# A change to a kernel

A Trainium2 kernel in raw Bass. Each change is traced through the code before it is run; then its result is given, and at the end why.

## The inputs

From the reference program:

~~~python
kernel_name = 'mk_flamingo_gated_d2_seqx_r8_9a86ac'
~~~

The reference program's inputs, by name, type and shape:

~~~text
x: float32 [4, 256, 256]
ctx_512: float32 [4, 256, 64]
g_xattn: float32 [2]
g_ffn: float32 [2]
L0_xattn_W0: float32 [8, 64, 32]
L0_xattn_a_self0: float32 [8, 32]
L0_xattn_a_neigh0: float32 [8, 32]
L0_xattn_b0: float32 [8, 32]
L0_xattn_W1: float32 [8, 256, 32]
L0_xattn_a_self1: float32 [8, 32]
L0_xattn_a_neigh1: float32 [8, 32]
L0_xattn_b1: float32 [8, 32]
L0_ffn_gate_w: float32 [704, 256]
L0_ffn_up_w: float32 [704, 256]
L0_ffn_down_w: float32 [256, 704]
L0_ffn_gate_s: float32 [704]
L0_ffn_up_s: float32 [704]
L0_ffn_down_s: float32 [256]
L1_xattn_Wq: float32 [64, 64]
L1_xattn_Wk: float32 [64, 64]
L1_xattn_gamma_raw: float32 []
L1_ffn_gate_w: float32 [8, 256]
L1_ffn_w1: float32 [8, 512, 256]
L1_ffn_w2: float32 [8, 256, 512]
L1_ffn_w3: float32 [8, 512, 256]
~~~

## The kernel

This version passes the check below. Parts that the changes do not touch are left out, as marked.

~~~python
from contextlib import ExitStack
import concourse.bass as bass
from concourse import mybir
F32, I32, U32 = mybir.dt.float32, mybir.dt.int32, mybir.dt.uint32
ALU = mybir.AluOpType
ACT = mybir.ActivationFunctionType
AX = mybir.AxisListType
P = 128
B, N, C = 4, 256, 256
T = B * N // P
D = 64
H, FO = 8, 32
WX = H * FO + 2 * H
INTER = 704
IT = -(-INTER // P)
E, F = 8, 512
# ... lines 17 to 23 left out
HT = T // 2
HN = HT * P
EPS = 1e-5
BIG = 1e10
LEAD, ULPS, LOGIT = 2e4, 2.0 ** -21, 2000.0
def rows(ap):
# ... lines 30 to 32 left out
    flat = ap if len(ap.shape) == 1 else ap.rearrange("a b -> (a b)")
    return flat.rearrange("(a n) -> a n", a=1).to_broadcast([P, n])
def build(nc, x_in, ctx_in, ctxT_in, g_xattn, g_ffn, gamma, w0_in, w0T_in, b0_in, w1_in, w1T_in, a_in, b1_in,
          gw_in, uw_in, dw_in, gs_in, us_in, ds_in, wq_in, wk_in, rg_in, e1_in, e3_in, e2_in,
          out, force_general=False):
    xn3_dram = nc.dram_tensor("xn3_rows", [B * N, C], F32, kind="Internal").ap()
    ctx = ExitStack()
    with ctx:
        def sb(name, shape, dt=F32):
            return ctx.enter_context(nc.sbuf_tensor(name, shape, dt))
        def sem(name):
            return ctx.enter_context(nc.semaphore(name))
        PS = ctx.enter_context(nc.psum_tensor("PS", [P, 8, 512], F32))
        ident = sb("ident", [P, P])
        ones = sb("ones", [P, P])
        before = sb("before", [P, P])
# ... lines 49 to 54 left out
        x = sb("x", [P, T, C])
        ctx_s = sb("ctx_s", [P, T, D])
        ctxT = sb("ctxT", [D, B * N])
        w0x = sb("w0x", [D, WX])
        w1x = sb("w1x", [P, 2, WX])
        b0 = sb("b0", [P, 2])
        b1 = sb("b1", [P, C])
        gates = sb("gates", [P, 5])
        tg = sb("tg", [P, 5])
        cc = sb("cc", [P, 4])
        e1 = sb("e1", [P, E * 1024])
        e3 = sb("e3", [P, E * 1024])
        e2 = sb("e2", [P, E * 1024])
        gw = e1[:, 5 * 1024:5 * 1024 + 2 * INTER].rearrange("p (k n) -> p k n", k=2)
        uw = e3[:, 5 * 1024:5 * 1024 + 2 * INTER].rearrange("p (k n) -> p k n", k=2)
        dw = e2[:, 5 * 1024:5 * 1024 + IT * C].rearrange("p (k n) -> p k n", k=IT)
        gs = sb("gs", [P, IT])
        us = sb("us", [P, IT])
        hgs = sb("hgs", [P, IT])
        cgu = sb("cgu", [P, IT])
        dsr = sb("dsr", [P, C])
        wq = sb("wq", [D, D])
# ... lines 77 to 90 stand in the diff
        xnT = sb("xnT", [P, 2, 2, HN])
        th = sb("th", [P, 2, F])
        wbuf = sb("wbuf", [P, 2, F])
        hT = sb("hT", [P, IT, HN])
# ... lines 95 to 100 stand in the diff
        a2 = sb("a2", [P, T, N])
        top8 = sb("top8", [P, 2, 8])
        rs = sb("rs", [P, 3, HT])
        stat = sb("stat", [P, HT, 6])
        mv = sb("mv", [P, HT, 2])
# ... lines 106 to 124 stand in the diff
        idxf = sb("idxf", [P, T, 2])
        O = sb("O", [P, 2, T, E])
        Os = sb("Os", [P, T, E])
        Dk = sb("Dk", [P, 2, T, E])
# ... lines 129 to 179 left out
        sim_copied = sem("sim_copied")
# ... lines 181 to 190 left out
        hotT_done = sem("hotT_done")
        hotT_copied = sem("hotT_copied")
        g0_done = sem("g0_done")
        g0_copied = sem("g0_copied")
        h0_done = sem("h0_done")
        h0_exp = sem("h0_exp")
        h0_ready = sem("h0_ready")
        feat_done = sem("feat_done")
        feat_copied = sem("feat_copied")
        out1_done = sem("out1_done")
        out1_read = sem("out1_read")
        out1_exp = sem("out1_exp")
        good_ready = sem("good_ready")
        graph_over = sem("graph_over")
        bad_counted = sem("bad_counted")
        flag_ready = sem("flag_ready")
# ... lines 207 to 241 left out
        hhT_copied = sem("hhT_copied")
        y_done = sem("y_done")
        y_scaled = sem("y_scaled")
# ... lines 245 to 261 stand in the diff
        BATCH_STEPS = PRE_STEPS + MID_STEPS + POST_STEPS + 2 * H * HEAD_STEPS
        block = ctx.enter_context(nc.Block())
        @block.sync
        def _(sp):
            xv = x_in.rearrange("(t p) c -> p t c", p=P)
            sp.dma_start(x[:, 0:HT, :], xv[:, 0:HT, :]).then_inc(x_loaded[0], 16)
            sp.dma_start(ctxT[:, :], ctxT_in).then_inc(qk_loaded, 16)
            sp.dma_start(ctx_s[:, :, :], ctx_in.rearrange("(t p) d -> p t d", p=P)).then_inc(ctx_loaded, 16)
            sp.dma_start(w0x[:, 0:H * FO], w0_in).then_inc(gat_loaded, 16)
            sp.dma_start(w1x[:, :, 0:H * FO], w1_in.rearrange("(k p) n -> p k n", p=P)).then_inc(gat_loaded, 16)
            sp.dma_start(b0[:, :], b0_in).then_inc(gat_loaded, 16)
            sp.dma_start(b1[:, :], rows(b1_in)).then_inc(gat_loaded, 16)
# ... lines 274 to 281 left out
            sp.dma_start(dw[0:INTER - full * P, full, :], dw_in[full * P:INTER, :]).then_inc(ffn_loaded, 16)
            sp.dma_start(dsr[:, :], rows(ds_in)).then_inc(ffn_loaded, 16)
            sp.dma_start(rg[:, :, :], rg_in.rearrange("(k p) n -> p k n", p=P)).then_inc(router_loaded, 16)
# ... lines 285 to 294 stand in the diff
                    load_expert(5)
                    load_expert(6)
                sp.wait_ge(x3_ready, h + 1)
                sp.dma_start(out.rearrange("(t p) c -> p t c", p=P)[:, h * HT:(h + 1) * HT, :],
                             xr[:, h * HT:(h + 1) * HT, :]).then_inc(out_stored, 16)
# ... lines 300 to 305 left out
        def _(pool):
            done = [0]
            def own(ins):
                done[0] += 1
                ins.then_inc(pool_done, 1)
                pool.wait_ge(pool_done, done[0])
            pool.memset(ones[:, :], 1.0).then_inc(consts, 1)
            pool.memset(nhalf[:, :], -0.5).then_inc(consts, 1)
            pool.memset(one8[:, :], 1.0).then_inc(consts, 1)
            own(pool.memset(ident[:, :], 0.0))
            pool.affine_select(out=ident[:, :], in_=ident[:, :], compare_op=ALU.not_equal, fill=1.0,
                               base=0, pattern=[[-1, P]], channel_multiplier=1).then_inc(consts, 1)
            own(pool.memset(before[:, :], 1.0))
            pool.affine_select(out=before[:, :], in_=before[:, :], compare_op=ALU.is_gt, fill=0.0,
# ... lines 320 to 326 left out
            pool.memset(zc[:, 0:2 * C], 0.0).then_inc(consts, 1)
# ... lines 328 to 331 left out
            def gather(j, q):
                pool.tensor_copy(gidx[q][:, :], idsu[:, bass.ds(j, 1)]).then_inc(gidx_set, 1)
# ... lines 334 to 339 left out
            def scatter(j, q):
                pool.tensor_copy(sidx[q][:, :], idsu[:, bass.ds(j, 1)]).then_inc(sidx_set, 1)
# ... lines 342 to 344 left out
                pool.indirect_dma_start(
                    out=out, out_offset=bass.IndirectOffsetOnAxis(ap=sidx[q][:, 0:1], axis=0),
                    in_=yv[q], in_offset=None,
                    bounds_check=bound, oob_is_err=False, compute_op=ALU.add).then_inc(scattered[q], 16)
# ... lines 349 to 378 left out
        def _(act):
            copy = ACT.Copy
# ... lines 381 to 385 left out
            act.dma_start(avec, a_in.rearrange("l (k p) n -> p l k n", p=P)).then_inc(logits_loaded, 16)
            act.dma_start(w0T, w0T_in.rearrange("(k p) n -> p k n", p=P)).then_inc(logits_loaded, 16)
            act.dma_start(w1T, w1T_in.rearrange("(k p) n -> p k n", p=P)).then_inc(logits_loaded, 16)
            act.wait_ge(gates_loaded, 48)
            act.activation(tg[:, 0:4], gates[:, 0:4], ACT.Tanh)
            act.activation(tg[:, 4:5], gates[:, 4:5], ACT.Tanh, scale=0.5).then_inc(gates_tanh, 1)
            def sims(h):
                for q in range(2):
                    act.wait_ge(qk_done, q + 1)
                    act.activation(qk[0:D, q * 512:(q + 1) * 512].rearrange("p (a n) -> p a n", a=1),
                                   PS[0:D, q:q + 1, :], copy).then_inc(qk_copied, 1)
                for q in range(2):
                    act.wait_ge(qk_done, q + 3)
                    act.activation(zb[0:D, q * 512:(q + 1) * 512], PS[0:D, 2 + q, :], copy).then_inc(qk_copied, 1)
                for q in range(4):
                    act.wait_ge(sim_done, q + 1)
                    act.activation(sim[:, 2 * q:2 * q + 2, :], PS[:, q, :].rearrange("p (a n) -> p a n", a=2),
                                   copy, scale=1.0 / 16.0).then_inc(sim_copied, 1)
# ... lines 404 to 414 stand in the diff
                act.activation(a2[:, :, :], sim[:, :, :], ACT.Tanh, scale=0.5).then_inc(act_done, 1)
                act.wait_ge(act_done, 1)
                act.activation(a2[:, :, :], a2[:, :, :], copy, bias=1.0).then_inc(sig_ready, 1)
# ... lines 418 to 447 stand in the diff
                    start = b * BATCH_STEPS + 1
                    for at in (PRE_STEPS, PRE_STEPS + H * HEAD_STEPS + MID_STEPS):
                        with act.Fori(0, H) as hd:
                            act.wait_ge(sem_g, start + hd * HEAD_STEPS + (at + 6))
                            act.activation(gEa[:, 0, :], gEb[:, 0, :], ACT.Exp, bias=gnm[:, 0:1],
                                           accum_out=gsum[:, 0:1])
                            act.activation(gEa[:, 1, :], gEb[:, 1, :], ACT.Exp, bias=gnm[:, 1:2],
                                           accum_out=gsum[:, 1:2]).then_inc(sem_g, 1)
                        act.wait_ge(sem_g, start + (at + H * HEAD_STEPS + 2))
                        act.activation(gEb[:, :, :], gEa[:, :, :], ACT.Exp).then_inc(sem_g, 1)
                act.wait_ge(sem_g, 1 + 2 * BATCH_STEPS)
            def graph_check(h):
                act.wait_ge(flag_ready, h + 1)
                r = act.value_load(flag[0:1, h:h + 1], min_val=0, max_val=1)
                with act.If(r):
                    general_path(h)
            def transposed(n):
                act.wait_ge(xnT_done, n + 1)
                if n >= 2:
                    act.wait_ge(ffn_u_done, IT * (n - 1))
                act.activation(xnT[:, n % 2, :, :], PS[:, 6:8, :], copy).then_inc(xnT_copied, 1)
            def ffn_norm(h):
                transposed(XT["ffn", h])
            def ffn_up(h, it):
# ... lines 472 to 478 left out
                act.activation(th[0:M, n % 2, :], PS[0:M, n % 2, :], ACT.Tanh,
                               scale=hgs[0:M, it:it + 1]).then_inc(ffn_tanh, 1)
            def router(h):
                transposed(XT["moe", h])
            steps = dict(sims=sims, logits=logits, sigmoids=sigmoids, graph_hot=graph_hot, graph_first=graph_first,
                         graph_hidden=graph_hidden, graph_feat=graph_feat, graph_out=graph_out,
                         graph_check=graph_check, ffn_norm=ffn_norm, ffn_up=ffn_up, router=router)
# ... lines 486 to 492 left out
            def copy_xgT(j, q):
                act.wait_ge(xgT_done, j + 1)
                act.activation(xgT[q], PS[:, 4, q * 256:(q + 1) * 256].rearrange("p (k n) -> p k n", k=2),
                               copy).then_inc(xgT_copied, 1)
# ... lines 497 to 499 left out
            def copy_hhT(j, q):
                act.wait_ge(hhT_done, j + 1)
                act.activation(hhT[q], PS[:, 5, :], copy).then_inc(hhT_copied, 1)
            def scale_y(j, q):
                act.wait_ge(y_done, j + 1)
                act.activation(yv[q], PS[:, 6 + q, 0:C], copy,
                               scale=coef[:, bass.ds(j, 1)]).then_inc(y_scaled, 1)
# ... lines 507 to 529 left out
        def _(dve):
            done = [0]
            def own(ins):
                done[0] += 1
                ins.then_inc(dve_done, 1)
                dve.wait_ge(dve_done, done[0])
# ... lines 536 to 541 left out
            def stats(src, n):
                for i in range(HT):
                    ins = dve.bn_stats(stat[:, i, :], src[:, i, :])
                own(ins)
                for i in range(HT):
                    ins = dve.bn_aggr(mv[:, i, :], stat[:, i, :])
                own(ins)
                dve.tensor_scalar(veps[:, :], mv[:, :, 1], EPS, None, ALU.add).then_inc(var_ready, 1)
                if n:
                    search(1)
                dve.wait_ge(rstd_ready, n + 1)
            def half(t, h):
                return t[:, h * HT:(h + 1) * HT, :]
            def thresholds():
                k = (TOPK - 1) % 8
                for t in range(0, T, 2):
                    removed = [None, None]
                    for r in range(ROUNDS):
# ... lines 560 to 565 left out
                        for q in range(2):
# ... lines 567 to 571 left out
                            else:
                                dve.scalar_tensor_tensor(out=a2[:, t + q, :], in0=sim[:, t + q, :],
                                                         scalar=top8[:, q, k:k + 1], in1=a2[:, t + q, :],
                                                         op0=ALU.is_ge, op1=ALU.mult).then_inc(a2_ready, 1)
# ... lines 576 to 578 left out
            def search(n):
                for _ in range(n):
                    if rounds_done[0] < ROUNDS * T // 2:
                        if rounds_done[0] == 0:
                            dve.wait_ge(sig_ready, 1)
                        if rounds_done[0] and rounds_done[0] % ROUNDS == 0:
                            dve.wait_ge(a2_ready, 2 * (rounds_done[0] // ROUNDS))
                        next(searching)
                        rounds_done[0] += 1
            def graph_hot(h):
                if h == 0:
                    dve.wait_ge(consts, CONSTS)
# ... lines 591 to 614 stand in the diff
                dve.wait_ge(gates_tanh, 1)
                own(dve.tensor_scalar(cc[:, 0:1], tg[:, 4:5], 0.5, 0.5, ALU.mult, ALU.add))
                own(dve.tensor_scalar(cc[:, 1:2], cc[:, 0:1], -1.0, 1.0, ALU.mult, ALU.add))
                own(dve.tensor_tensor(cc[:, 2:3], cc[:, 1:2], tg[:, 1:2], ALU.mult))
                own(dve.tensor_scalar(cc[:, 3:4], cc[:, 0:1], tg[:, 1:2], 0.25, ALU.mult, ALU.mult))
                dve.wait_ge(ffn_loaded, 16 * 7)
                own(dve.tensor_scalar(hgs[:, :], gs[:, :], 0.5, None, ALU.mult))
                own(dve.tensor_tensor(cgu[:, :], hgs[:, :], us[:, :], ALU.mult))
# ... lines 623 to 634 stand in the diff
                dve.wait_ge(st0_copied, 1)
                n = HT * 2 * H
                own(dve.scalar_tensor_tensor(out=gsm[:, 0:n].rearrange("p (t n) -> p t n", t=HT),
# ... lines 638 to 656 stand in the diff
                g = general[h]
                dve.memset(gnm[:, :], 0.0).then_inc(g, 1)
                def step(at, ins):
                    ins.then_inc(g, 1)
                def heads(start, at, b):
                    with dve.Fori(0, H) as hd:
                        k = start + hd * HEAD_STEPS + at
                        dve.wait_ge(g, k)
                        for m in range(2):
                            ins = dve.tensor_scalar(gD[:, m, :], ident[:, :],
                                                    gfeat[:, m, bass.ds(hd + (H * FO + H), 1)], None, ALU.mult)
                        ins.then_inc(g, 1)
                        dve.wait_ge(g, k + 2)
                        for m in range(2):
                            ins = dve.tensor_scalar(gEa[:, m, :], PS[:, 6, 0:N],
                                                    gfeat[:, m, bass.ds(hd + H * FO, 1)], None, ALU.add)
                        ins.then_inc(g, 1)
                        dve.wait_ge(g, k + 3)
                        dve.scalar_tensor_tensor(out=gEb[:, :, :], in0=gEa[:, :, :], scalar=0.2, in1=gEa[:, :, :],
                                                 op0=ALU.mult, op1=ALU.max).then_inc(g, 1)
# ... lines 677 to 683 stand in the diff
                        dve.wait_ge(g, k + 7)
                        dve.reciprocal(grs[:, :], gsum[:, :]).then_inc(g, 1)
                        dve.wait_ge(g, k + 9)
                        dve.tensor_copy(gEb[:, :, :], PS[:, 7, :].rearrange("p (a b) -> p a b", a=2)).then_inc(g, 1)
                        dve.wait_ge(g, k + 11)
                        for m in range(2):
                            ins = dve.tensor_scalar(gout[:, m, bass.ds(hd * FO, FO)],
                                                    PS[:, 6, m * FO:(m + 1) * FO], grs[:, m:m + 1], None, ALU.mult)
                        ins.then_inc(g, 1)
                with dve.Fori(0, 2) as b:
                    start = b * BATCH_STEPS + 1
                    dve.wait_ge(g, start)
                    dve.tensor_copy(gctxT[:, :], ctxT[:, bass.ds(b * N + h * HN, N)]).then_inc(g, 1)
                    dve.wait_ge(g, start + 2)
                    dve.tensor_copy(gfeat[:, :, :], PS[:, 6:8, 0:WX]).then_inc(g, 1)
                    heads(start, PRE_STEPS, b)
                    k = start + (PRE_STEPS + H * HEAD_STEPS)
                    dve.wait_ge(g, k + 1)
                    for m in range(2):
                        ins = dve.tensor_scalar(gEa[:, m, :], PS[:, 6, m * N:(m + 1) * N], b0[:, m:m + 1], 0.0,
                                                ALU.add, ALU.min)
                    ins.then_inc(g, 1)
                    dve.wait_ge(g, k + 3)
                    dve.tensor_scalar(gEa[:, :, :], gEb[:, :, :], -1.0, None, ALU.add).then_inc(g, 1)
                    dve.wait_ge(g, k + 4)
                    for m in range(2):
                        ins = dve.scalar_tensor_tensor(out=gout[:, m, :], in0=PS[:, 6, m * N:(m + 1) * N],
                                                       scalar=b0[:, m:m + 1], in1=gEa[:, m, :],
                                                       op0=ALU.add, op1=ALU.max)
                    ins.then_inc(g, 1)
                    dve.wait_ge(g, k + 6)
                    dve.tensor_copy(gfeat[:, :, :], PS[:, 6:8, 0:WX]).then_inc(g, 1)
                    heads(start, PRE_STEPS + H * HEAD_STEPS + MID_STEPS, b)
                    k = start + (PRE_STEPS + 2 * H * HEAD_STEPS + MID_STEPS)
                    dve.wait_ge(g, k)
                    dve.tensor_tensor(gout[:, :, :], gout[:, :, :], b1[:, :].unsqueeze(1).to_broadcast([P, 2, C]),
                                      ALU.add).then_inc(g, 1)
                    dve.wait_ge(g, k + 1)
                    dve.tensor_scalar(gEa[:, :, :], gout[:, :, :], 0.0, None, ALU.min).then_inc(g, 1)
# ... lines 723 to 734 stand in the diff
                    general_path(h)
                add_graph(h)
            def normalise(h, n):
                stats(half(xr, h), n)
                for i in range(HT):
                    ins = dve.tensor_scalar(xn[:, i, :], xr[:, h * HT + i, :], mv[:, i, 0:1], rstd[:, i:i + 1],
                                            ALU.subtract, ALU.mult)
                return ins
            def ffn_norm(h):
                if h == 1:
                    dve.wait_ge(xnT_done, 1)
                normalise(h, LN["ffn", h]).then_inc(xn_ready, 1)
            def ffn_up(h, it):
                n = h * IT + it
                M = min(P, INTER - it * P)
                dve.wait_ge(ffn_tanh, n + 1)
                own(dve.scalar_tensor_tensor(out=wbuf[0:M, n % 2, :], in0=th[0:M, n % 2, :], scalar=1.0,
                                             in1=PS[0:M, n % 2, :], op0=ALU.add, op1=ALU.mult))
                dve.wait_ge(ffn_u_done, n + 1)
                if h == 1:
                    dve.wait_ge(down_done, 1)
                dve.scalar_tensor_tensor(out=hT[0:M, it, :], in0=wbuf[0:M, n % 2, :], scalar=cgu[0:M, it:it + 1],
                                         in1=PS[0:M, 2 + n % 2, :], op0=ALU.mult, op1=ALU.mult)\
# ... lines 758 to 769 stand in the diff
                stats(half(xr, h), LN["attn", h])
                own(dve.tensor_scalar(rs[:, 0, :], rstd[:, :], cc[:, 2:3], None, ALU.mult))
                own(dve.scalar_tensor_tensor(out=rs[:, 1, :], in0=mv[:, :, 0], scalar=-1.0, in1=rs[:, 0, :],
                                             op0=ALU.mult, op1=ALU.mult))
                own(dve.tensor_scalar(rs[:, 2, :], rs[:, 0, :], 1.0, None, ALU.add))
                for i in range(HT):
                    ins = dve.tensor_scalar(xr[:, h * HT + i, :], xr[:, h * HT + i, :], rs[:, 2, i:i + 1],
                                            rs[:, 1, i:i + 1], ALU.mult, ALU.add)
                own(ins)
                dve.wait_ge(a2T_done, h + 1)
                xh = half(xr, h).rearrange("p t c -> p (t c)")
                dve.scalar_tensor_tensor(out=xh, in0=PS[:, 6:8, :].rearrange("p b c -> p (b c)"),
                                         scalar=cc[:, 3:4], in1=xh, op0=ALU.mult, op1=ALU.add)\
                   .then_inc(x3_ready, 1)
                dve.wait_ge(x3_ready, h + 1)
            def router(h):
# ... lines 786 to 790 left out
                normalise(h, LN["moe", h]).then_inc(xn_ready, 1)
                dve.wait_ge(scores_done, h + 1)
                dve.tensor_copy(half(sc, h), PS[:, 6, 0:HT * E].rearrange("p (t e) -> p t e", t=HT))\
                   .then_inc(scores_read, 1)
                dve.wait_ge(scores_read, h + 1)
                for t in range(h * HT, (h + 1) * HT):
                    ins = dve.max(out=mx8[:, t, :], in_=sc[:, t, :])
                own(ins)
                for t in range(h * HT, (h + 1) * HT):
                    ins = dve.max_index(out=ix8[:, t, :], in_max=mx8[:, t, :], in_values=sc[:, t, :])
                own(ins)
            FILL = {}
            steps = dict(graph_hot=graph_hot, graph_hidden=graph_hidden,
                         graph_feat=graph_feat, graph_out=graph_out, graph_check=graph_check,
                         ffn_norm=ffn_norm, ffn_up=ffn_up, ffn_down=ffn_down, attn=attn, router=router)
            for stage in SCHEDULE:
                name, *at = stage
                if name in steps:
                    steps[name](*at)
                search(FILL.get(stage, 0))
# ... lines 811 to 815 left out
            dve.tensor_tensor(Os[:, :, :], O[:, 0], O[:, 1], ALU.add).then_inc(onehots_ready, 1)
            for k in range(2):
                own(dve.tensor_tensor(Dk[:, k], mx8[:, :, k].unsqueeze(2).to_broadcast([P, T, E]), sc[:, :, :],
                                      ALU.subtract))
# ... lines 820 to 822 left out
            own(dve.scalar_tensor_tensor(out=ab[:, :, :], in0=sc[:, :, :], scalar=-1.0, in1=sc[:, :, :],
                                         op0=ALU.mult, op1=ALU.max))
# ... lines 825 to 847 left out
            dve.tensor_scalar(eoff[:, :], eblk[:, :], float(E - 1), 1024.0, ALU.min, ALU.mult).then_inc(eoff_ready, 1)
# ... lines 849 to 873 left out
            dve.tensor_tensor(idsu[:, :], PS[:, 6, NL:2 * NL], lst[:, :], ALU.add).then_inc(list_ready, 1)
            def gate(j, me):
                dve.wait_ge(silu_tanh, j + 1)
                dve.scalar_tensor_tensor(out=wbuf[:, me, :], in0=th[:, me, :], scalar=1.0, in1=PS[:, me, :],
                                         op0=ALU.add, op1=ALU.mult).then_inc(w_ready, 1)
                dve.wait_ge(w_ready, j + 1)
                dve.wait_ge(up3_done, j + 1)
                dve.tensor_tensor(hh[me], wbuf[:, me, :], PS[:, 2 + me, :], ALU.mult).then_inc(gated, 1)
# ... lines 882 to 892 left out
        def _(pe):
            def sims(h):
                pe.wait_ge(qk_loaded, 48)
                for n, w in ((0, wq), (1, wk)):
                    for q in range(2):
                        pe.matmul(PS[0:D, 2 * n + q, :], w[:, :], ctxT[:, q * 512:(q + 1) * 512],
                                  start=True, stop=True).then_inc(qk_done, 1)
                pe.wait_ge(qk_copied, 4)
                for t in range(T):
                    b = t // 2
                    mm = pe.matmul(PS[:, t // 2, (t % 2) * N:(t % 2 + 1) * N], qk[0:D, t * P:(t + 1) * P],
                                   zb[0:D, b * N:(b + 1) * N], start=True, stop=True)
                    if t % 2:
# ... lines 906 to 921 stand in the diff
                for b in range(2):
# ... lines 923 to 943 stand in the diff
                for i in range(HT):
# ... lines 945 to 951 stand in the diff
                pe.wait_ge(feat_copied, HT * (h + 1))
# ... lines 953 to 961 stand in the diff
                g = general[h]
                def heads(start, at):
                    with pe.Fori(0, H) as hd:
                        k = start + hd * HEAD_STEPS + at
                        pe.wait_ge(g, k + 1)
                        for m in range(2):
                            mm = pe.matmul(PS[:, 6, m * P:(m + 1) * P], ones[:, :], gD[:, m, :], start=True, stop=True)
                        mm.then_inc(g, 1)
                        pe.wait_ge(g, k + 8)
                        for m in range(2):
                            for n in range(2):
                                mm = pe.transpose(PS[:, 7, m * 256 + n * P:m * 256 + (n + 1) * P],
                                                  gEa[:, n, m * P:(m + 1) * P], ident[:, :])
                        mm.then_inc(g, 1)
                        pe.wait_ge(g, k + 10)
                        for n in range(2):
                            for m in range(2):
                                mm = pe.matmul(PS[:, 6, n * FO:(n + 1) * FO], gEb[:, m, n * P:(n + 1) * P],
                                               gfeat[:, m, bass.ds(hd * FO, FO)], start=(m == 0), stop=(m == 1))
                        mm.then_inc(g, 1)
                with pe.Fori(0, 2) as b:
                    start = b * BATCH_STEPS + 1
                    pe.wait_ge(g, start + 1)
                    for m in range(2):
                        mm = pe.matmul(PS[:, 6 + m, 0:WX], gctxT[:, m * P:(m + 1) * P], w0x[:, :],
# ... lines 987 to 989 left out
                    k = start + (PRE_STEPS + H * HEAD_STEPS)
                    pe.wait_ge(g, k)
                    for m in range(2):
                        for n in range(2):
                            mm = pe.transpose(PS[:, 6, m * 256 + n * P:m * 256 + (n + 1) * P],
                                              gout[:, n, m * P:(m + 1) * P], ident[:, :])
                    mm.then_inc(g, 1)
                    pe.wait_ge(g, k + 5)
                    for m in range(2):
                        for kk in range(2):
                            mm = pe.matmul(PS[:, 6 + m, 0:WX], gout[:, kk, m * P:(m + 1) * P], w1x[:, kk, :],
                                           start=(kk == 0), stop=(kk == 1))
                    mm.then_inc(g, 1)
                    heads(start, PRE_STEPS + H * HEAD_STEPS + MID_STEPS)
# ... lines 1004 to 1010 stand in the diff
                    general_path(h)
            def turn_tokens(n):
                pe.wait_ge(xn_ready, n + 1)
                for i in range(HT):
                    for k in range(2):
                        mm = pe.transpose(PS[:, 6 + k, i * P:(i + 1) * P], xn[:, i, k * P:(k + 1) * P], ident[:, :])
                mm.then_inc(xnT_done, 1)
            def ffn_norm(h):
                turn_tokens(XT["ffn", h])
                pe.wait_ge(xnT_copied, XT["ffn", h] + 1)
                if h == 0:
                    pe.wait_ge(ffn_loaded, 16 * 7)
                    pe.wait_ge(sim_copied, 4)
            def ffn_up(h, it):
                n = h * IT + it
                M = min(P, INTER - it * P)
                if n >= 2:
                    pe.wait_ge(ffn_h_ready, n - 1)
                for w, bank, ready in ((gw, n % 2, ffn_g_done), (uw, 2 + n % 2, ffn_u_done)):
                    for k in range(2):
                        mm = pe.matmul(PS[0:M, bank, :], w[:, k, it * P:it * P + M], xnT[:, h, k, :],
                                       start=(k == 0), stop=(k == 1))
                    mm.then_inc(ready, 1)
            def ffn_down(h):
                pe.wait_ge(ffn_h_ready, IT * (h + 1))
# ... lines 1036 to 1044 left out
            def attn(h):
# ... lines 1046 to 1058 left out
            def router(h):
# ... lines 1060 to 1067 left out
            steps = dict(sims=sims, logits=logits, graph_hot=graph_hot, graph_first=graph_first,
                         graph_hidden=graph_hidden, graph_feat=graph_feat, graph_out=graph_out,
                         graph_check=graph_check, ffn_norm=ffn_norm, ffn_up=ffn_up, ffn_down=ffn_down, attn=attn,
                         router=router)
# ... lines 1072 to 1092 left out
            pe.matmul(PS[:, 7, 0:1], ones[:, :], one8[:, 0:1], start=True, stop=True).then_inc(list_done, 1)
# ... lines 1094 to 1123 left out
            at = expert(0)
# ... lines 1125 to 1128 left out
            def pair(i, first=False):
                for q in range(2):
                    j = i * 2 + (1 + q)
                    me, other = (q + 1) % 2, q
                    at = expert(j)
# ... lines 1134 to 1197 left out
~~~

## The check

Each version is built for the chip and then run in the instruction-level simulator with its race detector on. The run must end, and the outputs must be finite and agree with the reference within bounds. A version can fail by a data race, a semaphore race, a deadlock, NaN or inf, wrong values, a read of memory that it has not written, or a refusal by the build. The simulator fills memory that was never written with NaN and refuses most reads of bytes that still belong to an earlier tile. The race detector takes semaphore waits and drains, with what follows from them, as order. Queue order serves between TensorE's matmuls and transposes, except in the row-tile case below; on another engine it does not order a compute instruction's write after an earlier compute instruction's read, whatever the distance. It also counts as data races, when nothing orders them, two engines on one PSUM bank and 32-partition quadrant, reads included; two matmuls from different row tiles of one tiling mode into one bank and quadrant; and two Pool instructions in which different Q7 cores both read or both write the same 16 partitions, the cores being counted from each operand's start partition. A wait on an engine's compute instruction covers its earlier compute instructions. Most reads of SBUF or PSUM bytes last written under another tensor's name are refused, padding included.

## Change 1, to the kernel above

~~~diff
--- before.py
+++ after.py
@@ -77,14 +77,14 @@
         wk = sb("wk", [D, D])
         rg = sb("rg", [P, 2, E])
         xr = x
-        mask = e1[:, 7 * 1024:8 * 1024].rearrange("p (t c) -> p t c", t=HT)
-        hot = e3[:, 7 * 1024:8 * 1024].rearrange("p (t c) -> p t c", t=HT)
-        hotT = e2[:, 7 * 1024:8 * 1024].rearrange("p (b m c) -> p b m c", b=2, m=2)
-        g0T = sb("g0T", [D, HN])
-        h0T = sb("h0T", [P, 2, HN])
-        feat = sb("feat", [P, HT, WX])
+        at = (7 * 1024, 3 * 1024)
+        mask = [e1[:, a:a + 1024].rearrange("p (t c) -> p t c", t=HT) for a in at]
+        hot = [e3[:, a:a + 1024].rearrange("p (t c) -> p t c", t=HT) for a in at]
+        hotT = [e2[:, a:a + 1024].rearrange("p (b m c) -> p b m c", b=2, m=2) for a in at]
+        g0T = [sb("g0T", [D, HN]), e3[0:D, 4 * 1024:4 * 1024 + HN]]
+        h0T = [sb("h0T", [P, 2, HN]), e2[:, 4 * 1024:5 * 1024].rearrange("p (k n) -> p k n", k=2)]
+        feat = [sb("feat", [P, HT, WX]), sb("feat1", [P, HT, WX])]
         st0 = sb("st0", [P, T, 2 * H])
-        za = sb("za", [P, HT * C])
         zb = sb("zb", [P, HT * C])
         zc = sb("zc", [P, HT * C])
         xn = sb("xn", [P, HT, C])
@@ -95,6 +95,7 @@
         w0T = wbuf[:, 0, 0:2 * D].rearrange("p (k n) -> p k n", k=2)
         avec = wbuf[:, 0, 2 * D:2 * D + 4 * 2 * H].rearrange("p (l k n) -> p l k n", l=2, k=2)
         w1T = wbuf[:, 1, :].rearrange("p (k n) -> p k n", k=2)
+        z = [zb, zc]
         qk = zc
         sim = sb("sim", [P, T, N])
         work = sb("work", [P, 2, N])
@@ -106,19 +107,20 @@
         veps = sb("veps", [P, HT])
         rstd = sb("rstd", [P, HT])
         top = sb("top", [P, HT, 8])
-        good = sb("good", [P, HT + 2 * HT * 2 * H])
+        lead = sb("lead", [P, 2, HT])
+        good = sb("good", [P, 2, HT + 2 * HT * 2 * H])
         gsm = sb("gsm", [P, 2 * HT * 2 * H])
-        gmin = sb("gmin", [P, 2])
+        gmin = sb("gmin", [P, 2, 2])
         flag = sb("flag", [P, 2], I32)
         gctxT = sb("gctxT", [D, N])
-        gfeat = feat[:, 0:2, :]
+        gfeat = feat[0][:, 0:2, :]
         gD = sb("gD", [P, 2, P])
-        gEa = h0T[:, 0, :].rearrange("p (a n) -> p a n", a=2)
-        gEb = h0T[:, 1, :].rearrange("p (a n) -> p a n", a=2)
+        gEa = h0T[0][:, 0, :].rearrange("p (a n) -> p a n", a=2)
+        gEb = h0T[0][:, 1, :].rearrange("p (a n) -> p a n", a=2)
         gnm = sb("gnm", [P, 2])
         gsum = sb("gsum", [P, 2])
         grs = sb("grs", [P, 2])
-        gout = feat[:, 2:4, 0:C]
+        gout = feat[0][:, 2:4, 0:C]
         sc = sb("sc", [P, T, E])
         mx8 = sb("mx8", [P, T, 8])
         ix8 = sb("ix8", [P, T, 8], U32)
@@ -245,17 +247,17 @@
         sidx_set = sem("sidx_set")
         scattered = [sem(f"scattered{q}") for q in range(2)]
         CONSTS = 11
-        LN = {("graph", 0): 0, ("ffn", 0): 1, ("graph", 1): 2, ("ffn", 1): 3,
+        BANK = (6, 4)
+        LN = {("graph", 0): 0, ("graph", 1): 1, ("ffn", 0): 2, ("ffn", 1): 3,
               ("attn", 0): 4, ("moe", 0): 5, ("attn", 1): 6, ("moe", 1): 7}
         XT = {("ffn", 0): 0, ("ffn", 1): 1, ("moe", 0): 2, ("moe", 1): 3}
-        SCHEDULE = ([("sims", 0), ("logits", 0), ("graph_hot", 0), ("graph_first", 0), ("graph_hidden", 0),
-                     ("graph_feat", 0), ("sigmoids", 0),
-                     ("graph_out", 0), ("graph_check", 0), ("ffn_norm", 0)]
-                    + [s for it, g in enumerate(["graph_hot", "graph_first", "graph_hidden", "graph_feat",
-                                                 "graph_out", "graph_check"])
-                       for s in [("ffn_up", 0, it), (g, 1)]]
-                    + [("ffn_down", 0), ("ffn_norm", 1), ("ffn_up", 1, 0), ("ffn_up", 1, 1),
-                       ("attn", 0), ("ffn_up", 1, 2), ("ffn_up", 1, 3), ("router", 0),
+        SCHEDULE = ([("sims", 0), ("graph_hot", 0), ("graph_first", 0), ("logits", 0), ("graph_hot", 1),
+                     ("graph_hidden", 0), ("graph_first", 1), ("graph_feat", 0), ("graph_hidden", 1),
+                     ("graph_out", 0), ("graph_feat", 1), ("sigmoids", 0), ("graph_check", 0), ("graph_out", 1),
+                     ("ffn_norm", 0), ("graph_check", 1)]
+                    + [("ffn_up", 0, it) for it in range(2)] + [("ffn_norm", 1)]
+                    + [("ffn_up", 0, it) for it in range(2, IT)] + [("ffn_down", 0), ("ffn_up", 1, 0),
+                       ("ffn_up", 1, 1), ("ffn_up", 1, 2), ("attn", 0), ("ffn_up", 1, 3), ("router", 0),
                        ("ffn_up", 1, 4), ("ffn_up", 1, 5), ("ffn_down", 1), ("attn", 1), ("router", 1)])
         HEAD_STEPS = 12
         PRE_STEPS, MID_STEPS, POST_STEPS = 3, 7, 5
@@ -285,10 +287,11 @@
             def load_expert(e):
                 for w, src in ((e1, e1_in), (e3, e3_in), (e2, e2_in)):
                     sp.dma_start(w[:, e * 1024:(e + 1) * 1024], src[e]).then_inc(experts_loaded, 16)
-            for e in range(5):
+            for e in range(3):
                 load_expert(e)
             sp.wait_ge(graph_over, 2)
-            load_expert(7)
+            for e in (3, 4, 7):
+                load_expert(e)
             for h in range(2):
                 if h == 1:
                     sp.wait_ge(down_done, 2)
@@ -404,11 +407,11 @@
             def logits(h):
                 act.wait_ge(gat_loaded, 16 * 4)
                 act.wait_ge(wa_done, 1)
-                act.activation(w0x[:, H * FO:WX], PS[0:D, 5, 0:2 * H], copy)
-                act.activation(w1x[:, :, H * FO:WX], PS[:, 5, 2 * H:6 * H].rearrange("p (k n) -> p k n", k=2),
+                act.activation(w0x[:, H * FO:WX], PS[0:D, 0, 0:2 * H], copy)
+                act.activation(w1x[:, :, H * FO:WX], PS[:, 0, 2 * H:6 * H].rearrange("p (k n) -> p k n", k=2),
                                copy).then_inc(wa_copied, 1)
                 act.wait_ge(st0_done, 1)
-                act.activation(st0[:, :, :], PS[:, 4, 0:T * 2 * H].rearrange("p (t n) -> p t n", t=T),
+                act.activation(st0[:, :, :], PS[:, 1, 0:T * 2 * H].rearrange("p (t n) -> p t n", t=T),
                                copy).then_inc(st0_copied, 1)
             def sigmoids(h):
                 act.wait_ge(sim_copied, 4)
@@ -418,30 +421,23 @@
             def graph_hot(h):
                 for b in range(2):
                     act.wait_ge(hotT_done, 2 * h + b + 1)
-                    if h == 1:
-                        act.wait_ge(out1_done, 1)
-                    act.activation(hotT[:, b, :, :], PS[:, 6 + b, :].rearrange("p (m n) -> p m n", m=2),
+                    act.activation(hotT[h][:, b, :, :], PS[:, BANK[h] + b, :].rearrange("p (m n) -> p m n", m=2),
                                    copy).then_inc(hotT_copied, 1)
             def graph_first(h):
                 act.wait_ge(g0_done, h + 1)
-                if h == 1:
-                    act.wait_ge(h0_done, 1)
-                act.activation(g0T[:, :], PS[0:D, 6, :], copy).then_inc(g0_copied, 1)
+                act.activation(g0T[h][:, :], PS[0:D, BANK[h], :], copy).then_inc(g0_copied, 1)
             def graph_hidden(h):
                 act.wait_ge(h0_done, h + 1)
                 for k in range(2):
-                    ins = act.activation(zb[:, k * HN:(k + 1) * HN], PS[:, 6 + k, :], ACT.Exp, bias=b0[:, k:k + 1])
+                    ins = act.activation(z[h][:, k * HN:(k + 1) * HN], PS[:, BANK[h] + k, :], ACT.Exp, bias=b0[:, k:k + 1])
                 ins.then_inc(h0_exp, 1)
             def graph_feat(h):
                 for i in range(HT):
                     act.wait_ge(feat_done, HT * h + i + 1)
-                    if h == 1:
-                        act.wait_ge(out1_done, 1)
-                        act.wait_ge(good_ready, 1)
-                    act.activation(feat[:, i, :], PS[:, 6 + i % 2, 0:WX], copy).then_inc(feat_copied, 1)
+                    act.activation(feat[h][:, i, :], PS[:, BANK[h] + i % 2, 0:WX], copy).then_inc(feat_copied, 1)
             def graph_out(h):
                 act.wait_ge(out1_done, h + 1)
-                act.activation(zb[:, :], PS[:, 6:8, :].rearrange("p b n -> p (b n)"), ACT.Exp).then_inc(out1_exp, 1)
+                act.activation(z[h][:, :], PS[:, BANK[h]:BANK[h] + 2, :].rearrange("p b n -> p (b n)"), ACT.Exp).then_inc(out1_exp, 1)
             def general_path(h):
                 sem_g = general[h]
                 with act.Fori(0, 2) as b:
@@ -591,24 +587,22 @@
                 dve.wait_ge(x_loaded[h], 16)
                 stats(half(x, h), LN["graph", h])
                 for i in range(HT):
-                    ins = dve.tensor_scalar(za[:, i * C:(i + 1) * C], x[:, h * HT + i, :], mv[:, i, 0:1],
+                    ins = dve.tensor_scalar(mask[h][:, i, :], x[:, h * HT + i, :], mv[:, i, 0:1],
                                             rstd[:, i:i + 1], ALU.subtract, ALU.mult)
                 own(ins)
-                own(dve.tensor_scalar(mask[:, :, :].rearrange("p a b -> p (a b)"), za[:, :], 1.0, BIG,
-                                      ALU.subtract, ALU.mult))
-                for i in range(HT):
-                    ins = dve.max(out=top[:, i, :], in_=mask[:, i, :])
+                flat = mask[h].rearrange("p a b -> p (a b)")
+                own(dve.tensor_scalar(flat, flat, 1.0, BIG, ALU.subtract, ALU.mult))
+                for i in range(HT):
+                    ins = dve.max(out=top[:, i, :], in_=mask[h][:, i, :])
                 own(ins)
-                if h == 1:
-                    dve.wait_ge(hotT_done, 2)
-                for i in range(HT):
-                    ins = dve.tensor_scalar(hot[:, i, :], mask[:, i, :], top[:, i, 0:1], None, ALU.is_ge)
+                for i in range(HT):
+                    ins = dve.tensor_scalar(hot[h][:, i, :], mask[h][:, i, :], top[:, i, 0:1], None, ALU.is_ge)
                     ins.then_inc(hot_ready, 1)
-                own(dve.scalar_tensor_tensor(out=good[:, 4:8], in0=top[:, :, 0], scalar=-1.0,
+                own(dve.scalar_tensor_tensor(out=lead[:, 0, :], in0=top[:, :, 0], scalar=-1.0,
                                              in1=top[:, :, 0], op0=ALU.mult, op1=ALU.max))
-                own(dve.tensor_scalar(good[:, 8:12], good[:, 4:8], ULPS, LEAD, ALU.mult, ALU.add))
-                own(dve.tensor_tensor(good[:, 4:8], top[:, :, 0], top[:, :, 1], ALU.subtract))
-                own(dve.tensor_tensor(good[:, 0:4], good[:, 4:8], good[:, 8:12], ALU.is_gt))
+                dve.tensor_tensor(lead[:, 1, :], top[:, :, 0], top[:, :, 1], ALU.subtract)
+                own(dve.tensor_scalar(lead[:, 0, :], lead[:, 0, :], ULPS, LEAD, ALU.mult, ALU.add))
+                own(dve.tensor_tensor(good[:, h, 0:HT], lead[:, 1, :], lead[:, 0, :], ALU.is_gt))
                 if h == 0:
                     setup()
             def setup():
@@ -623,12 +617,10 @@
                 dve.tensor_scalar(dsr[:, :], dsr[:, :], tg[:, 2:3], None, ALU.mult).then_inc(scales_ready, 1)
             def graph_hidden(h):
                 dve.wait_ge(h0_exp, h + 1)
-                own(dve.tensor_scalar(za[:, :], zb[:, :], 1.0, 1.0, ALU.min, ALU.subtract))
-                if h == 1:
-                    dve.wait_ge(feat_done, HT)
+                own(dve.tensor_scalar(z[h][:, :], z[h][:, :], 1.0, 1.0, ALU.min, ALU.subtract))
                 for k in range(2):
-                    ins = dve.scalar_tensor_tensor(out=h0T[:, k, :], in0=PS[:, 6 + k, :], scalar=b0[:, k:k + 1],
-                                                   in1=za[:, k * HN:(k + 1) * HN], op0=ALU.add, op1=ALU.max)
+                    ins = dve.scalar_tensor_tensor(out=h0T[h][:, k, :], in0=PS[:, BANK[h] + k, :],
+                                                   scalar=b0[:, k:k + 1], in1=z[h][:, k * HN:(k + 1) * HN], op0=ALU.add, op1=ALU.max)
                 ins.then_inc(h0_ready, 1)
             def graph_feat(h):
                 dve.wait_ge(feat_copied, HT * (h + 1))
@@ -638,19 +630,20 @@
                                              in0=half(st0, h), scalar=-1.0, in1=half(st0, h),
                                              op0=ALU.mult, op1=ALU.max))
                 own(dve.scalar_tensor_tensor(out=gsm[:, n:2 * n].rearrange("p (t n) -> p t n", t=HT),
-                                             in0=feat[:, :, H * FO:WX], scalar=-1.0, in1=feat[:, :, H * FO:WX],
+                                             in0=feat[h][:, :, H * FO:WX], scalar=-1.0, in1=feat[h][:, :, H * FO:WX],
                                              op0=ALU.mult, op1=ALU.max))
-                own(dve.tensor_scalar(good[:, HT:HT + 2 * n], gsm[:, :], LOGIT, None, ALU.is_le))
-                own(dve.tensor_reduce(gmin[:, 0:1], good[:, :], AX.X, ALU.min))
-                dve.tensor_scalar(gmin[:, 1:2], gmin[:, 0:1], -1.0, 1.0 if not force_general else 2.0,
+                own(dve.tensor_scalar(good[:, h, HT:HT + 2 * n], gsm[:, :], LOGIT, None, ALU.is_le))
+                own(dve.tensor_reduce(gmin[:, h, 0:1], good[:, h, :], AX.X, ALU.min))
+                dve.tensor_scalar(gmin[:, h, 1:2], gmin[:, h, 0:1], -1.0, 1.0 if not force_general else 2.0,
                                   ALU.mult, ALU.add).then_inc(good_ready, 1)
             def graph_out(h):
                 dve.wait_ge(out1_exp, h + 1)
-                own(dve.tensor_scalar(za[:, :], zb[:, :], 1.0, 1.0, ALU.min, ALU.subtract))
-                own(dve.tensor_tensor(za[:, :], PS[:, 6:8, :].rearrange("p b n -> p (b n)"), za[:, :], ALU.max))
+                own(dve.tensor_scalar(z[h][:, :], z[h][:, :], 1.0, 1.0, ALU.min, ALU.subtract))
+                own(dve.tensor_tensor(z[h][:, :], PS[:, BANK[h]:BANK[h] + 2, :].rearrange("p b n -> p (b n)"),
+                                      z[h][:, :], ALU.max))
             def add_graph(h):
                 xh = half(xr, h).rearrange("p t c -> p (t c)")
-                dve.scalar_tensor_tensor(out=xh, in0=za[:, :], scalar=tg[:, 0:1], in1=xh,
+                dve.scalar_tensor_tensor(out=xh, in0=z[h][:, :], scalar=tg[:, 0:1], in1=xh,
                                          op0=ALU.mult, op1=ALU.add).then_inc(graph_over, 1)
                 dve.wait_ge(graph_over, h + 1)
             def general_path(h):
@@ -677,7 +670,7 @@
                         dve.wait_ge(g, k + 4)
                         dve.tensor_tensor(gEb[:, :, :].rearrange("p a b -> p (a b)"),
                                           gEb[:, :, :].rearrange("p a b -> p (a b)"),
-                                          mask[:, :, :].rearrange("p a b -> p (a b)")[:, bass.ds(b * (2 * N), 2 * N)],
+                                          mask[h].rearrange("p a b -> p (a b)")[:, bass.ds(b * (2 * N), 2 * N)],
                                           ALU.add).then_inc(g, 1)
                         dve.wait_ge(g, k + 5)
                         dve.tensor_reduce(gnm[:, :], gEb[:, :, :], AX.X, ALU.max, negate=True).then_inc(g, 1)
@@ -723,12 +716,12 @@
                     dve.wait_ge(g, k + 3)
                     dve.tensor_scalar(gEa[:, :, :], gEb[:, :, :], -1.0, None, ALU.add).then_inc(g, 1)
                     dve.wait_ge(g, k + 4)
-                    dve.tensor_tensor(za[:, bass.ds(b * (2 * C), 2 * C)].rearrange("p (a c) -> p a c", a=2),
+                    dve.tensor_tensor(z[h][:, bass.ds(b * (2 * C), 2 * C)].rearrange("p (a c) -> p a c", a=2),
                                       gEa[:, :, :], gout[:, :, :], ALU.max).then_inc(g, 1)
                 dve.wait_ge(g, 1 + 2 * BATCH_STEPS)
             def graph_check(h):
                 dve.wait_ge(bad_counted, h + 1)
-                dve.tensor_scalar(flag[:, h:h + 1], PS[:, 5, 0:1], 1.0, None, ALU.min).then_inc(flag_ready, 1)
+                dve.tensor_scalar(flag[:, h:h + 1], PS[:, 3, 0:1], 1.0, None, ALU.min).then_inc(flag_ready, 1)
                 dve.wait_ge(flag_ready, h + 1)
                 r = dve.value_load(flag[0:1, h:h + 1], min_val=0, max_val=1)
                 with dve.If(r):
@@ -758,12 +751,12 @@
                    .then_inc(ffn_h_ready, 1)
             def ffn_down(h):
                 dve.wait_ge(down_done, h + 1)
-                dve.tensor_tensor(za[:, :].rearrange("p (t c) -> p t c", t=HT),
+                dve.tensor_tensor(z[h][:, :].rearrange("p (t c) -> p t c", t=HT),
                                   PS[:, 4:6, :].rearrange("p b (t c) -> p (b t) c", t=2),
                                   dsr[:, :].unsqueeze(1).to_broadcast([P, HT, C]), ALU.mult).then_inc(down_read, 1)
                 dve.wait_ge(down_read, h + 1)
                 own(dve.tensor_tensor(half(xr, h).rearrange("p t c -> p (t c)"),
-                                      half(xr, h).rearrange("p t c -> p (t c)"), za[:, :], ALU.add))
+                                      half(xr, h).rearrange("p t c -> p (t c)"), z[h][:, :], ALU.add))
             def attn(h):
                 while rounds_done[0] < ROUNDS * HT // 2 * (h + 1):
                     search(1)
@@ -906,16 +899,17 @@
                         mm.then_inc(sim_done, 1)
             def logits(h):
                 pe.wait_ge(logits_loaded, 48)
+                pe.wait_ge(sim_copied, 2)
                 for k in range(2):
-                    pe.matmul(PS[0:D, 5, 0:2 * H], w0T[:, k, :], avec[:, 0, k, :], start=(k == 0), stop=(k == 1))
+                    pe.matmul(PS[0:D, 0, 0:2 * H], w0T[:, k, :], avec[:, 0, k, :], start=(k == 0), stop=(k == 1))
                 for f in range(2):
                     for k in range(2):
-                        mm = pe.matmul(PS[:, 5, (f + 1) * 2 * H:(f + 2) * 2 * H], w1T[:, k, f * P:(f + 1) * P],
+                        mm = pe.matmul(PS[:, 0, (f + 1) * 2 * H:(f + 2) * 2 * H], w1T[:, k, f * P:(f + 1) * P],
                                        avec[:, 1, k, :], start=(k == 0), stop=(k == 1))
                 mm.then_inc(wa_done, 1)
                 pe.wait_ge(wa_copied, 1)
                 for t in range(T):
-                    mm = pe.matmul(PS[:, 4, t * 2 * H:(t + 1) * 2 * H], ctxT[:, t * P:(t + 1) * P],
+                    mm = pe.matmul(PS[:, 1, t * 2 * H:(t + 1) * 2 * H], ctxT[:, t * P:(t + 1) * P],
                                    w0x[:, H * FO:WX], start=True, stop=True)
                 mm.then_inc(st0_done, 1)
             def graph_hot(h):
@@ -923,21 +917,21 @@
                     pe.wait_ge(hot_ready, HT * h + 2 * b + 2)
                     for m in range(2):
                         for n in range(2):
-                            mm = pe.transpose(PS[:, 6 + b, m * 256 + n * P:m * 256 + (n + 1) * P],
-                                              hot[:, 2 * b + n, m * P:(m + 1) * P], ident[:, :])
+                            mm = pe.transpose(PS[:, BANK[h] + b, m * 256 + n * P:m * 256 + (n + 1) * P],
+                                              hot[h][:, 2 * b + n, m * P:(m + 1) * P], ident[:, :])
                     mm.then_inc(hotT_done, 1)
             def graph_first(h):
                 pe.wait_ge(ctx_loaded, 16)
                 pe.wait_ge(hotT_copied, 2 * h + 2)
                 for b in range(2):
                     for m in range(2):
-                        mm = pe.matmul(PS[0:D, 6, b * 256:(b + 1) * 256], ctx_s[:, h * HT + 2 * b + m, :],
-                                       hotT[:, b, m, :], start=(m == 0), stop=(m == 1))
+                        mm = pe.matmul(PS[0:D, BANK[h], b * 256:(b + 1) * 256], ctx_s[:, h * HT + 2 * b + m, :],
+                                       hotT[h][:, b, m, :], start=(m == 0), stop=(m == 1))
                 mm.then_inc(g0_done, 1)
             def graph_hidden(h):
                 pe.wait_ge(g0_copied, h + 1)
                 for k in range(2):
-                    mm = pe.matmul(PS[:, 6 + k, :], w0x[:, k * P:(k + 1) * P], g0T[:, :], start=True, stop=True)
+                    mm = pe.matmul(PS[:, BANK[h] + k, :], w0x[:, k * P:(k + 1) * P], g0T[h][:, :], start=True, stop=True)
                 mm.then_inc(h0_done, 1)
             def graph_feat(h):
                 pe.wait_ge(h0_ready, h + 1)
@@ -945,7 +939,7 @@
                     if i >= 2:
                         pe.wait_ge(feat_copied, HT * h + i - 1)
                     for k in range(2):
-                        mm = pe.matmul(PS[:, 6 + i % 2, 0:WX], h0T[:, k, i * P:(i + 1) * P], w1x[:, k, :],
+                        mm = pe.matmul(PS[:, BANK[h] + i % 2, 0:WX], h0T[h][:, k, i * P:(i + 1) * P], w1x[:, k, :],
                                        start=(k == 0), stop=(k == 1))
                     mm.then_inc(feat_done, 1)
             def graph_out(h):
@@ -953,9 +947,10 @@
                 for i in range(HT):
                     b, n = i // 2, i % 2
                     for m in range(2):
-                        mm = pe.matmul(PS[:, 6 + b, n * 256:(n + 1) * 256], hotT[:, b, m, n * P:(n + 1) * P],
-                                       feat[:, 2 * b + m, 0:H * FO], start=(m == 0), stop=False)
-                    mm = pe.matmul(PS[:, 6 + b, n * 256:(n + 1) * 256], ones[0:1, :], b1[0:1, :],
+                        mm = pe.matmul(PS[:, BANK[h] + b, n * 256:(n + 1) * 256],
+                                       hotT[h][:, b, m, n * P:(n + 1) * P],
+                                       feat[h][:, 2 * b + m, 0:H * FO], start=(m == 0), stop=False)
+                    mm = pe.matmul(PS[:, BANK[h] + b, n * 256:(n + 1) * 256], ones[0:1, :], b1[0:1, :],
                                    start=False, stop=True)
                 mm.then_inc(out1_done, 1)
             def general_path(h):
@@ -1004,7 +999,8 @@
                 pe.wait_ge(g, 1 + 2 * BATCH_STEPS)
             def graph_check(h):
                 pe.wait_ge(good_ready, h + 1)
-                pe.matmul(PS[:, 5, 0:1], ones[:, :], gmin[:, 1:2], start=True, stop=True).then_inc(bad_counted, 1)
+                pe.wait_ge(sim_copied, 4)
+                pe.matmul(PS[:, 3, 0:1], ones[:, :], gmin[:, h, 1:2], start=True, stop=True).then_inc(bad_counted, 1)
                 pe.wait_ge(flag_ready, h + 1)
                 r = pe.value_load(flag[0:1, h:h + 1], min_val=0, max_val=1)
                 with pe.If(r):
~~~

### Trace

**Step 1. The hunks in order.**
- Buffers: `mask`, `hot`, `hotT` become two-entry lists at columns 7*1024 and 3*1024 of `e1`, `e3`, `e2`. `g0T[1]` sits in `e3` from 4*1024, `h0T[1]` in `e2` at 4*1024. `feat1` is new and `za` is gone.
- `z = [zb, zc]`, with `qk = zc` kept.
- `lead` is new; `good` and `gmin` gain an h axis; `gfeat`, `gout`, `gEa`, `gEb` point at entry 0.
- `BANK = (6, 4)`. `LN` renumbers ("graph",1) to 1 and ("ffn",0) to 2. `SCHEDULE` interleaves the two graph halves.
- SP loads experts 0 to 2 early, and 3, 4, 7 after `graph_over` 2.
- ACT: logits read banks 0 and 1. Graph stages use `BANK[h]`, and the h == 1 waits go.
- DVE: graph_hot works in `mask[h]`, leads go through `lead`, `z[h]` replaces `za`, and the flag is read from bank 3. Waits on `hotT_done` 2 and `feat_done` HT go.
- PE: logits wait `sim_copied` 2, the graph stages use `BANK[h]`, and graph_check uses bank 3 after `sim_copied` 4.

**Step 2. Expert regions.** Does an expert load hit a graph buffer? `for e in range(3)` covers columns 0 to 3071. Half 1 uses 3072 to 5119, half 0 uses 7168 to 8191. `gw` and `uw` run from 5120 to 6527, `dw` from 5120 to 6655, so neither meets `h0T[1]`, which ends at 5119. Loads 3, 4 and 7 follow `sp.wait_ge(graph_over, 2)`, after `add_graph(1)`. No overlap.

**Step 3. Space.** `za` returns 4096 bytes and `feat1` takes 4*272*4 = 4352. `lead` takes 32, `good` adds 132*4 = 528, and `gmin` adds 8. The growth is 824 bytes before padding. The total cannot be formed because many allocations are left out.

**Step 4. PSUM for logits and the flag.** PE writes bank 0 after `sim_copied` 2, by which time ACT has read sim banks 0 and 1. The bank 1 write follows `wa_copied`. ACT's reads of banks 2 and 3 are in different banks. The flag matmul in bank 3 follows `sim_copied` 4, and the second one follows PE's own wait on `flag_ready` 1, after the DVE read. `ffn_up` reaches bank 1 only after PE's wait on `good_ready`, which DVE raises after waiting on `st0_copied`. These are ordered.

**Step 5. Banks 4 to 7 in the graph stages.** For h = 1: transposes go into 4 and 5, and `hotT_copied` 4 precedes g0 in bank 4. `g0_copied` 2 precedes h0 in 4 and 5, and `h0_ready` 2, after the DVE reads, precedes the feat matmuls. In feat, i = 2 waits `feat_copied` 5 and i = 3 waits 6. h = 0 runs the same chain in 6 and 7. Their counters stay in stage order because every stage lists 0 before 1. In this chain the halves share no bank.

**Step 6. `z` over `zb` and `zc`.** `zb` and `qk` are read by the sim matmuls. ACT overwrites them in graph_hidden after `h0_done`, a later PE increment, so the reads are covered. Pool's `memset(zc[:, 0:2 * C])` has its surrounding lines left out. DVE waits `consts` at `CONSTS` before any hot row, and graph_hidden(1) descends from that; whether this memset is among the 11 cannot be counted from the print. It stays an open point of small weight.

**Step 7. The lead arithmetic.** `lead[:, 0]` is closed by `own`, and `lead[:, 1]` is written without its own wait. The following `own(tensor_scalar ...)` waits for a later DVE instruction, which covers it. Both are written before the `is_gt`.

**Step 8. The renumbered `LN`.** DVE stats run in the order hot0, hot1, ffn0, ffn1, attn0, moe0, attn1, moe1, matching 0 to 7, so the `rstd_ready` counts agree. But `stats` does more with n: `if n: search(1)`, placed before `dve.wait_ge(rstd_ready, n + 1)`. For graph_hot(0), n = 0 and no search runs. For graph_hot(1), n is now 1, so `search(1)` runs there. What does it wait for?

**Step 9. First call of `search`.** Nothing has advanced `rounds_done`: stage graph_hot(0) had n = 0, `setup` calls no search, and `FILL = {}` gives `search(0)`. So `rounds_done[0] == 0`, below `ROUNDS * T // 2`, and the code issues `dve.wait_ge(sig_ready, 1)`. In the old numbering the first nonzero n on DVE was ("ffn", 0), after ("sigmoids", 0) in the schedule.

**Step 10. Who raises `sig_ready`.** The printed producer is ACT's sigmoids: `act.activation(a2..., copy, bias=1.0).then_inc(sig_ready, 1)`. The new ACT order is sims 0, graph_hot 0, graph_first 0, logits 0, graph_hot 1, graph_hidden 0, graph_first 1, graph_feat 0, graph_hidden 1, graph_out 0, graph_feat 1, sigmoids 0. ACT must therefore first pass graph_hot(1), whose b = 0 trip waits `hotT_done` at 2*1 + 0 + 1 = 3.

**Step 11. Closing the circle.** PE gave `hotT_done` 2 in graph_hot(0). The third increment needs `pe.wait_ge(hot_ready, HT * h + 2 * b + 2)` = 4 + 0 + 2 = 6. DVE's graph_hot(0) raised `hot_ready` to 4. Increments 5 and 6 come from the `hot[1]` instructions, which stand after `stats(half(x, h), LN["graph", h])` in graph_hot(1), behind the `sig_ready` wait. DVE waits on ACT, ACT on PE, PE on DVE. The Trainium skill's overview says each engine has its own instruction stream and they synchronize only through semaphores; a blocked wait on DVE's stream holds its later instructions.

**Step 12. Is there a way out?** The driver loop on ACT is in left-out lines, but DVE's printed one walks `SCHEDULE` in order, and ACT's `steps` dictionary names sigmoids among its stages. Even graph_hidden(0) does not run on DVE before graph_hot(1), so ACT could not pass graph_feat(0) either. No data value or timing enters: DVE meets this wait on every run.

**Step 13. Weighing.** Banks, expert regions and lead writes close. The `consts` coverage and the space total are only open points. The wait cycle through `sig_ready`, `hotT_done` 3 and `hot_ready` 6 is certain on every schedule and comes early. The forecast is that the run stops in a deadlock in DVE's graph_hot(1).

Verdict before the run: it deadlocks (chance of passing: 4 in 100).

### Result

The version deadlocked.

~~~text
DeadlockException: Deadlock detected!
simulate(): machine quiescent with 59 timeline(s) still parked — deadlock:
  core 0 I-129: parked on SemWait { wait: SyncWait { sync_type: semaphore, id: 116, ant_name: Some("var_ready"), wait_mode: sem_ge_imm, wait_value: Some(3), wait_reg: None }, receive_overhead_ns: 35 }
  core 0 I-2006: parked on SemWait { wait: SyncWait { sync_type: semaphore, id: 131, ant_name: Some("hot_ready"), wait_mode: sem_ge_imm, wait_value: Some(6), wait_reg: None }, receive_overhead_ns: 29 }
[cut]
~~~

## Trying a fix

Steps 8 to 11 found this cycle. The wait for `hot_ready` 6 is PE's in `graph_hot(1)`; `var_ready` 3, likely of the left-out `rstd` producer, shows that two `stats` calls got past their increment. The list is cut before DVE's wait. The search is now to skip the second graph norm too, now n = 1.

~~~diff
--- before.py
+++ after.py
@@ -544,5 +544,5 @@
                 own(ins)
                 dve.tensor_scalar(veps[:, :], mv[:, :, 1], EPS, None, ALU.add).then_inc(var_ready, 1)
-                if n:
+                if n > LN["graph", 1]:
                     search(1)
                 dve.wait_ge(rstd_ready, n + 1)
~~~

`graph_hot(1)` now raises `hot_ready` 5 to 8 without `sig_ready`. The first search falls in `ffn_norm(0)`, after sigmoids in the schedule, and the loop in `attn` makes up the round that is no longer run early. No semaphore count changes. The banks and the two `z` buffers close in the printed lines. The left-out lines around `zc` and `a2_ready` remain the main risk of a second, hidden fault. Chance of passing: 84 in 100.

The patched version passed the check.

The pass confirms that holding the search back until `n` is above 1 ends the deadlock and that no second fault shows in the simulator; the patched version was not run on a chip. It cures the fault. It gives up one search round beside the wait for `rstd` in the second graph norm, and keeps the rest of the change. The try's reading of the `var_ready` waiter, and its stated risk around `zc` and `a2_ready`, rested on left-out lines.

## Why change 1 failed

The rule that decides: a wait is safe only if its producer can be reached without anything that stands behind the wait. It comes from the code plus the Trainium skill's account of separate engine streams joined by semaphores.

In the old kernel the second graph half had `n` = 2 and ran after `sigmoids`, and the first nonzero call, `("ffn", 0)`, also followed it. The one graph norm that stood before `sigmoids` had `n` = 0. That number and the order of `SCHEDULE` together protected the bare test `if n:`.

A chip would hang too (not run).

The trace in hindsight. The forecast was right, and by the true cause. Steps 8 to 11 decided it, and they hold. Step 3's 824 bytes recounts as 256 + 32 + 528 + 8. Its space doubt is settled, since the version was built and simulated. Step 6's doubt over the `zc` memset and `consts` rested on left-out lines; the patched version keeps the printed lines and the checker reports nothing. Step 12 leaned on ACT's left-out driver loop. No second fault was named, and the patched version showed none.

To carry over. When stages are reordered or an index table is renumbered, check every branch that tests the index. For any wait that it issues, confirm that nothing the producer must first pass needs work that stands behind that wait; work that the waiting engine issued before the wait does no harm.
